# A change to a kernel

A Trainium2 kernel in raw Bass. Each change is traced through the code before it is run; then its result is given, and at the end why.

## The inputs

From the reference program:

~~~python
kernel_name = 'mk_gnn_resnorm_d1_gnn_r64_b99fca'
_drawn_inputs = setup_inputs
def setup_inputs(seed: int=0):
    np.random.seed(seed)
    _w = jnp.asarray
    def _rec_inputs():
        import jax
        import jax.numpy as jnp
        _gk = jax.random.key(seed)
        x = -0.000202 + 1 * jax.random.normal(jax.random.fold_in(_gk, 1), (100000, 128), jnp.float32)
        src = jax.random.randint(jax.random.fold_in(_gk, 2), (25000,), 0, 100000, jnp.int32)
        dst = jnp.minimum((100000 * jax.random.uniform(jax.random.fold_in(_gk, 3), (25000,)) ** 2.0).astype(jnp.int32), 99999)
        _o = jnp.argsort(dst, stable=True)
        src = src[_o]
        dst = dst[_o]
        edge_attr_128 = -5.16925e-05 + 1.00005 * jax.random.normal(jax.random.fold_in(_gk, 11), (25000, 128), jnp.float32)
        edge_weight1 = jax.random.uniform(jax.random.fold_in(_gk, 13), (25000, 1), jnp.float32, 0.0, 0.999999)
        return (x, src, dst, edge_attr_128, edge_weight1)
    x, src, dst, edge_attr_128, edge_weight1 = _rec_inputs()
    def _L0_gnn_setup():
        import jax, jax.numpy as jnp
        import numpy as np
        N_NODES = 50000
        N_EDGES = 12500
        IN_CH = 128
        OUT_CH = 128
        EDGE_DIM = 128
        key = jax.random.key(seed)
        ks = jax.random.split(key, 10)
        x = jax.random.normal(ks[0], (N_NODES, IN_CH), dtype=jnp.float32)
        edge_index = jax.random.randint(ks[1], (2, N_EDGES), 0, N_NODES, dtype=jnp.int64)
        edge_attr = jax.random.normal(ks[2], (N_EDGES, EDGE_DIM), dtype=jnp.float32)
        conf = jax.random.uniform(ks[3], (N_EDGES, 1), dtype=jnp.float32)
        d_in = IN_CH * 2 + EDGE_DIM
        s1 = 1.0 / np.sqrt(d_in)
        s2 = 1.0 / np.sqrt(OUT_CH)
        s3 = 1.0 / np.sqrt(OUT_CH + 1)
        W1 = jax.random.uniform(ks[4], (d_in, OUT_CH), jnp.float32, -s1, s1)
        b1 = jax.random.uniform(ks[5], (OUT_CH,), jnp.float32, -s1, s1)
        W2 = jax.random.uniform(ks[6], (OUT_CH, OUT_CH), jnp.float32, -s2, s2)
        b2 = jax.random.uniform(ks[7], (OUT_CH,), jnp.float32, -s2, s2)
        Wa = jax.random.uniform(ks[8], (OUT_CH + 1, 1), jnp.float32, -s3, s3)
        ba = jax.random.uniform(ks[9], (1,), jnp.float32, -s3, s3)
        return {'x': x, 'edge_index': edge_index, 'edge_attr': edge_attr, 'calibrated_vlm_conf': conf, 'W1': W1, 'b1': b1, 'W2': W2, 'b2': b2, 'Wa': Wa, 'ba': ba}
    _L0_gnn_all = _L0_gnn_setup()
    _L0_gnn_in = {k: v for k, v in _L0_gnn_all.items() if k in ('W1', 'b1', 'W2', 'b2', 'Wa', 'ba')}
    del _L0_gnn_all
    return {'x': x, 'src': src, 'dst': dst, 'edge_attr_128': edge_attr_128, 'edge_weight1': edge_weight1, 'L0_gnn_W1': _L0_gnn_in['W1'], 'L0_gnn_b1': _L0_gnn_in['b1'], 'L0_gnn_W2': _L0_gnn_in['W2'], 'L0_gnn_b2': _L0_gnn_in['b2'], 'L0_gnn_Wa': _L0_gnn_in['Wa'], 'L0_gnn_ba': _L0_gnn_in['ba']}
def setup_inputs(seed=0):
    import zlib
    import numpy as np
    out = dict(_drawn_inputs(seed))
    spreads = {}
    factors = {'edge_weight1': 8.0, 'L0_gnn_b1': 8.0, 'L0_gnn_b2': 3.398, 'L0_gnn_Wa': 8.0}
    for name, (base, spread) in spreads.items():
        noise = np.random.default_rng([zlib.crc32(name.encode()), seed]).standard_normal(out[name].shape)
        drawn = base * np.exp(spread * noise) if base else spread * noise
        out[name] = jnp.asarray(drawn.astype(out[name].dtype))
    for name, factor in factors.items():
        out[name] = (out[name] * factor).astype(out[name].dtype)
    return out
~~~

## The kernel

This version passes the check below. Parts that the changes do not touch are left out, as marked.

~~~python
from contextlib import ExitStack
import concourse.bass as bass
from concourse import mybir
from concourse.alu_op_type import AluOpType as ALU
ACT = mybir.ActivationFunctionType
F32 = mybir.dt.float32
I32 = mybir.dt.int32
AX_X = mybir.AxisListType.X
P = 128
EPS = 1e-5
FAR = 1 << 20
G = 4
SETS = 4
SLOTS = 6
AHEAD = 4
ROWS = 11
STATS = 6
def sizes(n_nodes, n_edges, f):
# ... lines 19 to 22 left out
    assert per_part % ROWS == 0
    chunks = per_part // ROWS
    rest = n_nodes - per_part * P
    return tiles, groups, per_part, chunks, rest
def build(nc, x, src, dstw, attr, conf, W1, b1, W2, b2, Wa, ba, out):
    N, F = x.shape
    T, GROUPS, PER, CHUNKS, REST = sizes(N, src.shape[0] * src.shape[1], F)
    PERQ = [(0, 1), (2,), (3, 4), (5,)]
    ITERS = min(GROUPS // SETS, CHUNKS // SLOTS)
    LAST_GROUPS = range(ITERS * SETS, GROUPS)
    LAST_CHUNKS = range(ITERS * SLOTS, CHUNKS)
    ROOT = float(F) ** 0.5
    ACT_ROWS = 6
    ESTEPS = 2 * G
    SSTEPS = 15
    RSQRT_BITS = 0x5F3759DF
    with ExitStack() as ctx:
        def sb(name, shape, dt=F32):
            return ctx.enter_context(nc.sbuf_tensor(name, shape, dt))
        def psum(name, shape):
            return ctx.enter_context(nc.psum_tensor(name, shape, F32))
        def sem(name):
            return ctx.enter_context(nc.semaphore(name))
        def sems(name, n):
            return [sem(f"{name}{i}") for i in range(n)]
        ident = sb("ident", [P, P])
        ones_row = sb("ones_row", [1, P])
        w1 = sb("w1", [P, 3, F])
        b1_col = sb("b1_col", [P, 1])
        w2x = sb("w2x", [P, F + 1])
        w2_turned = sb("w2_turned", [P, P])
        b2x = sb("b2x", [1, F + 1])
        b2_col = sb("b2_col", [P, 1])
        wa_col = sb("wa_col", [P, 1])
        wa_conf = sb("wa_conf", [P, 1])
        ba_one = sb("ba_one", [1, 1])
        src_idx = sb("src_idx", [P, T], I32)
        dst_win = sb("dst_win", [P, T + 2], I32)
        dst_f = sb("dst_f", [P, T + 2])
        gather_idx = sb("gather_idx", [P, GROUPS, 2 * G], I32)
        keep = sb("keep", [P, T])
        is_head = sb("is_head", [P, T])
        skip = sb("skip", [P, T])
# ... lines 66 to 71 stand in the diff
        attr_in = sb("attr_in", [P, SETS, G, F])
        turned = sb("turned", [P, 3, G * P])
        hid = sb("hid", [P, G * P])
        logit = sb("logit", [P, G])
        weight = sb("weight", [P, G])
        gated = sb("gated", [P, SETS, G, F])
        acc = sb("acc", [P, 2, G, F])
        head = sb("head", [P, F])
        e_stats = sb("e_stats", [P, G, STATS])
# ... lines 81 to 86 stand in the diff
        rest_in = sb("rest_in", [P, F])
        rest_fix = sb("rest_fix", [P, F])
        match = sb("match", [P, P])
# ... lines 90 to 95 stand in the diff
        misc_ps = psum("misc_ps", [P, 512])
        def msg(j):
            return msg_ps[:, j // 2, (j % 2) * 256:(j % 2) * 256 + F + 1]
        consts_in = sem("consts_in")
        edges_in = sem("edges_in")
        pool_const = sem("pool_const")
        w2_in_ps = sem("w2_in_ps")
        w2_turned_ok = sem("w2_turned_ok")
        wa_in_ps = sem("wa_in_ps")
        w2_ready = sem("w2_ready")
        lin_ready = sem("lin_ready")
        prep = sem("prep")
        idx_ready = sems("idx_ready", SETS)
        gathered = sems("gathered", SETS)
        attr_landed = sems("attr_landed", SETS)
        turned_ps_ready = sem("turned_ps_ready")
        turned_ready = sem("turned_ready")
        hid_ps_ready = sem("hid_ps_ready")
        hid_ready = sem("hid_ready")
        msg_ready = sem("msg_ready")
        logit_ready = sem("logit_ready")
        weight_ready = sem("weight_ready")
        gated_ready = sem("gated_ready")
        edge_step = sem("edge_step")
        rows_free = sems("rows_free", SETS)
        x_landed = sems("x_landed", SLOTS)
        node_stat = sem("node_stat")
        node_step = sem("node_step")
        scale_ready = sems("scale_ready", SLOTS)
        act_normed = sems("act_normed", SLOTS)
        dve_normed = sems("dve_normed", SLOTS)
        stored = sems("stored", SLOTS)
        rest_landed = sem("rest_landed")
        rest_normed = sem("rest_normed")
        rest_stored = sem("rest_stored")
        e_stat = sem("e_stat")
        e_scale = sems("e_scale", SETS)
        final_step = sem("final_step")
        rest_step = sem("rest_step")
        rest_scale = sem("rest_scale")
        fix_step = sem("fix_step")
        ridx_ready = sems("ridx_ready", SETS)
        out_ready = sems("out_ready", SETS)
        scattered = sems("scattered", SETS)
        fix_idx_ready = sem("fix_idx_ready")
        fix_gathered = sem("fix_gathered")
        first_ps = sem("first_ps")
        match_ready = sem("match_ready")
# ... lines 144 to 150 stand in the diff
        def chunk_of(view, c):
            return view[:, bass.ds(c * ROWS, ROWS), :]
        def tiles_of(t, g, n=G):
            return t[:, bass.ds(g * G, n)]
        @block.sync
        def _(sp):
            for dst, source in ((src_idx[:], src), (dst_win[:], dstw), (logit_lin[:], conf)):
                sp.dma_start(dst, source).then_inc(edges_in, 16)
            consts = [
                (w1[:], W1.rearrange("(c k) o -> k c o", c=3)),
                (b1_col[:], b1.rearrange("(o u) -> o u", u=1)),
                (w2x[:, 0:F], W2),
                (b2x[0:1, 0:F], b2.rearrange("(u o) -> u o", u=1)),
                (b2_col[:], b2.rearrange("(o u) -> o u", u=1)),
                (wa_col[:], Wa[0:F, :]),
                (wa_conf[:], Wa[F:F + 1, :].partition_broadcast(P)),
                (ba_one[:], ba.rearrange("(u o) -> u o", u=1)),
            ]
            for dst, source in consts:
                sp.dma_start(dst, source).then_inc(consts_in, 16)
            def load_nodes(c, u):
                sp.dma_start(nodes[:, u], chunk_of(x_main, c)).then_inc(x_landed[u], 16)
            def load_attr(g, s):
                sp.dma_start(attr_in[:, s], tiles_of(attr_rows, g)).then_inc(attr_landed[s], 16)
            def store_nodes(c, u, it):
# ... lines 176 to 198 stand in the diff
                    sp.wait_ge(turned_ps_ready, 3 * (g + 1))
                    load_attr(g + SETS, s)
                cs = [LAST_CHUNKS[g - LAST_GROUPS[0]]] if g - LAST_GROUPS[0] < len(LAST_CHUNKS) else []
                for c in cs:
                    if c + AHEAD < CHUNKS:
                        u2 = (c + AHEAD) % SLOTS
# ... lines 205 to 212 stand in the diff
            pool.memset(ones_row[:], 1.0).then_inc(pool_const, 1)
# ... lines 214 to 226 stand in the diff
                    pool.indirect_dma_start(
                        out=rows[:, s, j, :], out_offset=None, in_=x[:, :],
                        in_offset=bass.IndirectOffsetOnAxis(ap=idx_slot[:, s, j:j + 1], axis=0),
                    ).then_inc(gathered[s], 16)
            for s in range(SETS):
                pool.sem_inc(rows_free[s], 1)
            with pool.Fori(1, ITERS + 1) as nth:
                for s in range(SETS):
                    gather(nth, s)
            for g in LAST_GROUPS:
                gather(g // SETS + 1, g % SETS)
            pool.wait_ge(fix_idx_ready, 1)
            pool.indirect_dma_start(
                out=rest_fix[:, :], out_offset=None, in_=x[:, :],
                in_offset=bass.IndirectOffsetOnAxis(ap=fix_idx[:, 0:1], axis=0),
            ).then_inc(fix_gathered, 16)
            for u in range(SLOTS):
# ... lines 244 to 250 stand in the diff
                    pool.indirect_dma_start(
                        out=out[:, :], out_offset=bass.IndirectOffsetOnAxis(ap=ridx_slot[:, s, j:j + 1], axis=0),
                        in_=gated[:, s, j, :], in_offset=None, bounds_check=N - 1, oob_is_err=False,
                    ).then_inc(scattered[s], 16)
            with pool.Fori(1, GROUPS // SETS + 1) as nth:
                for s in range(SETS):
                    scatter(nth, s)
            for g in range(GROUPS // SETS * SETS, GROUPS):
                scatter(g // SETS + 1, g % SETS)
            pool.wait_ge(fix_ready, 1)
            pool.indirect_dma_start(
                out=out[:, :], out_offset=bass.IndirectOffsetOnAxis(ap=fix_idx[:, 1:2], axis=0),
                in_=rest_in[:, :], in_offset=None, bounds_check=N - 1, oob_is_err=False,
            ).then_inc(fix_scattered, 16)
# ... lines 265 to 288 stand in the diff
            def norm(u, it):
                act.wait_ge(scale_ready[u], 2 * (it + 1))
                for r in range(ACT_ROWS):
                    last = act.activation(nodes[:, u, r, :], nodes[:, u, r, :], ACT.Identity,
                                          scale=n_sc[:, u, 6, r:r + 1], bias=n_sc[:, u, 7, r:r + 1])
                last.then_inc(act_normed[u], 1)
            def quarter(g, g_it, s, c_it, us):
                edges(g, g_it, s)
                for u in us[:1]:
                    norm(u, c_it)
# ... lines 299 to 325 stand in the diff
            pe.matmul(misc_ps[:, 256:257], w2_turned[:], wa_col[:], start=True, stop=True)
            pe.matmul(misc_ps[0:1, 260:261], b2_col[:], wa_col[:], start=True, stop=True).then_inc(wa_in_ps, 1)
            def group(g, g_it, s):
                pe.wait_ge(gathered[s], 16 * 2 * G * (g_it + 1))
                for c in range(3):
# ... lines 331 to 354 stand in the diff
                group(g, g // SETS, g % SETS)
            pe.wait_ge(prep, 1)
            pe.matmul(misc_ps[:, 0:P], dst_f[:, 1:2].to_broadcast([P, P]), ident[:], start=True,
                      stop=True).then_inc(first_ps, 1)
            pe.wait_ge(match_ready, 1)
            lg = LAST_GROUPS[-1]
# ... lines 361 to 366 stand in the diff
            def step(ins):
                done[0] += 1
                ins.then_inc(prep, 1)
            def settle():
                dve.wait_ge(prep, done[0])
            dve.wait_ge(edges_in, 16 * 3)
            d, before, after = dst_f[:, 1:T + 1], dst_f[:, 0:T], dst_f[:, 2:T + 2]
            step(dve.tensor_copy(dst_f[:], dst_win[:]))
            step(dve.tensor_copy(gather_idx[:, :, 0:G], src_idx[:].rearrange("p (g j) -> p g j", j=G)))
            settle()
            step(dve.tensor_scalar(gather_idx[:, :, G:2 * G], dst_f[:, 1:T + 1].rearrange("p (g j) -> p g j", j=G),
                                   float(N - 1), None, ALU.min))
            settle()
            for s in range(SETS):
                dve.tensor_copy(idx_slot[:, s], gather_idx[:, s]).then_inc(idx_ready[s], 1)
# ... lines 382 to 389 stand in the diff
            first, last_, prev, nxt = dst_f[:, 1:2], dst_f[:, T:T + 1], dst_f[:, 0:1], dst_f[:, T + 1:T + 2]
            step(dve.tensor_tensor(small[:, 0:1], first, prev, ALU.is_equal))
            step(dve.tensor_tensor(small[:, 1:2], first, last_, ALU.is_equal))
            step(dve.tensor_tensor(small[:, 2:3], nxt, last_, ALU.is_equal))
            settle()
            step(dve.tensor_tensor(small[:, 3:4], small[:, 1:2], small[:, 2:3], ALU.mult))
            settle()
            step(dve.tensor_scalar(small[:, 4:5], small[:, 3:4], -1.0, 1.0, ALU.mult, ALU.add))
            settle()
            step(dve.tensor_tensor(small[:, 5:6], small[:, 4:5], small[:, 0:1], ALU.mult))
            settle()
            step(dve.tensor_scalar(small[:, 6:7], small[:, 5:6], -float(FAR), float(FAR), ALU.mult, ALU.add))
            settle()
            step(dve.tensor_tensor(fix_idx[:, 1:2], small[:, 6:7], first, ALU.add))
            settle()
            dve.tensor_copy(fix_idx[:, 0:1], first).then_inc(fix_idx_ready, 1)
            dve.wait_ge(consts_in, 16 * 8)
            step(dve.tensor_scalar(logit_lin[:], logit_lin[:], wa_conf[:, 0:1], None, ALU.mult))
            dve.wait_ge(w2_in_ps, 1)
            dve.tensor_copy(w2_turned[:], misc_ps[:, 0:P]).then_inc(w2_turned_ok, 1)
            dve.wait_ge(wa_in_ps, 1)
# ... lines 411 to 417 stand in the diff
                n = [0]
                def then(ins, wait=True):
                    n[0] += 1
                    ins.then_inc(sem_, 1)
                    if wait:
                        dve.wait_ge(sem_, base + n[0])
                then(dve.tensor_tensor(mean2, mean_e, mean_o, ALU.add), False)
                then(dve.tensor_tensor(apart, mean_e, mean_o, ALU.subtract), False)
                then(dve.tensor_tensor(v, m2_e, m2_o, ALU.add))
                then(dve.scalar_tensor_tensor(a, apart, F / 4.0, apart, ALU.mult, ALU.mult))
                then(dve.scalar_tensor_tensor(v, v, F * EPS, a, ALU.add, ALU.add))
                then(dve.tensor_scalar(y.bitcast(I32), v.bitcast(I32), -0.5, float(RSQRT_BITS), ALU.mult, ALU.add))
                for three in (3.0, 12.0, 768.0):
                    then(dve.tensor_tensor(a, y, y, ALU.mult))
                    then(dve.tensor_tensor(a, a, v, ALU.mult))
                    then(dve.scalar_tensor_tensor(y, a, -three, y, ALU.add, ALU.mult))
                dve.tensor_scalar(sc[:, 6], y, -ROOT / 8192, None, ALU.mult).then_inc(final, 1)
                dve.scalar_tensor_tensor(sc[:, 7], mean2, 0.5 * ROOT / 8192, y, ALU.mult, ALU.mult).then_inc(final, 1)
                assert n[0] == SSTEPS
            def node_stats(c, u, it):
                dve.wait_ge(x_landed[u], 16 * (it + 1))
                for r in range(ROWS):
                    last = dve.bn_stats(n_stats[:, r, :], nodes[:, u, r, :])
                last.then_inc(node_stat, 1)
                dve.wait_ge(node_stat, c + 1)
                scales(n_stats[:], n_sc[:, u], node_step, SSTEPS * c, scale_ready[u])
            def node_norm(u, it):
                dve.wait_ge(scale_ready[u], 2 * (it + 1))
                for r in range(ACT_ROWS, ROWS):
                    last = dve.tensor_scalar(nodes[:, u, r, :], nodes[:, u, r, :], n_sc[:, u, 6, r:r + 1],
                                             n_sc[:, u, 7, r:r + 1], ALU.mult, ALU.add)
                last.then_inc(dve_normed[u], 1)
            def turn(g, g_it, s, more_idx):
                dve.wait_ge(gathered[s], 16 * 2 * G * (g_it + 1))
                if more_idx:
                    dve.tensor_copy(idx_slot[:, s], gather_idx[:, bass.ds(g + SETS, 1), :].rearrange("p u j -> p (u j)")
# ... lines 454 to 465 stand in the diff
                    prev_acc = acc[:, b, j - 1, :] if j else acc[:, 1 - b, G - 1, :]
                    if j:
                        dve.wait_ge(edge_step, base + 2 * j)
                    dve.scalar_tensor_tensor(acc[:, b, j, :], prev_acc, keep[:, bass.ds(g * G + j, 1)],
                                             gated[:, s, j, :], ALU.mult, ALU.add).then_inc(edge_step, 1)
                    dve.scalar_tensor_tensor(head[:], gated[:, s, j, :], is_head[:, bass.ds(g * G + j, 1)],
                                             head[:], ALU.mult, ALU.add).then_inc(edge_step, 1)
                dve.wait_ge(edge_step, base + 2 * G)
                dve.tensor_tensor(tiles_of(stash, g), acc[:, b], rows[:, s, G:2 * G, :], ALU.add
                                  ).then_inc(rows_free[s], 1)
            def quarter(g, g_it, s, c0, c_it, us, more_idx):
                turn(g, g_it, s, more_idx)
                for u in us:
                    node_stats(c0 + u, u, c_it)
                logits(g)
# ... lines 481 to 487 stand in the diff
                cs = [LAST_CHUNKS[i]] if i < len(LAST_CHUNKS) else []
                c_it = cs[0] // SLOTS if cs else 0
                quarter(g, g // SETS, g % SETS, c_it * SLOTS, c_it, [c % SLOTS for c in cs], g + SETS < GROUPS)
            dve.wait_ge(rest_landed, 16)
            dve.bn_stats(r_stats[0:REST, :], rest_in[0:REST, :]).then_inc(rest_step, 1)
            dve.wait_ge(rest_step, 1)
            scales(r_stats[0:REST].rearrange("p (u k) -> p u k", u=1), r_sc[0:REST], rest_step, 1, rest_scale)
            dve.wait_ge(rest_scale, 2)
# ... lines 496 to 508 stand in the diff
            for s in range(SETS):
                finish(s, 0, s)
            dve.wait_ge(first_ps, 1)
            dve.tensor_scalar(match[:], misc_ps[:, 0:P], last_, None, ALU.is_equal).then_inc(fix_step, 1)
            dve.wait_ge(fix_step, 1)
            dve.tensor_tensor(match[:], match[:], upper[:], ALU.mult).then_inc(match_ready, 1)
            dve.wait_ge(fix_gathered, 16)
            dve.tensor_tensor(rest_fix[:], rest_fix[:], head[:], ALU.add).then_inc(fix_step, 1)
            dve.wait_ge(fix_step, 2)
            dve.wait_ge(tails_ps, 1)
            dve.tensor_tensor(rest_fix[:], rest_fix[:], misc_ps[:, 0:P], ALU.add).then_inc(fix_step, 1)
            dve.wait_ge(fix_step, 3)
            dve.wait_ge(rest_normed, 1)
            dve.bn_stats(r_stats[:, :], rest_fix[:, :]).then_inc(rest_step, 1)
            dve.wait_ge(rest_step, SSTEPS + 2)
            scales(r_stats[:].rearrange("p (u k) -> p u k", u=1), r_sc[:], rest_step, SSTEPS + 2, rest_scale)
            dve.wait_ge(rest_scale, 4)
            dve.wait_ge(rest_stored, 16)
            dve.tensor_scalar(rest_in[:], rest_fix[:], r_sc[:, 6, :], r_sc[:, 7, :],
                              ALU.mult, ALU.add).then_inc(fix_ready, 1)
            with dve.Fori(1, GROUPS // SETS) as it:
                for s in range(SETS):
# ... lines 531 to 536 stand in the diff
    import concourse.bacc as bacc
    from concourse.bass_utils import run_bass_kernel_spmd
    N, F = x.shape
    E = src.shape[0]
    T = -(-E // (P * G)) * G
    fill = P * T - E
    dst = np.ascontiguousarray(dst)
    line = np.concatenate([np.full(1, -1, dst.dtype), dst, np.full(fill + 1, N, dst.dtype)])
    arrays = {
        "x": np.ascontiguousarray(x),
        "src": np.concatenate([src, np.zeros(fill, dst.dtype)]).reshape(P, T),
        "dst_window": np.ascontiguousarray(np.lib.stride_tricks.sliding_window_view(line, T + 2)[::T]),
        "edge_attr": np.concatenate([edge_attr_128, np.zeros((fill, F), np.float32)]),
        "edge_weight": np.concatenate([edge_weight1, np.zeros((fill, 1), np.float32)]).reshape(P, T),
        "W1": np.ascontiguousarray(L0_gnn_W1), "b1": np.ascontiguousarray(L0_gnn_b1),
# ... lines 552 to 555 left out
    args = [nc.dram_tensor(n, a.shape, mybir.dt.from_np(a.dtype), kind="ExternalInput").ap()
            for n, a in arrays.items()]
    out = nc.dram_tensor("out", (N, F), F32, kind="ExternalOutput").ap()
# ... lines 559 to 561 left out
~~~

## The check

Each version is built for the chip and then run in the instruction-level simulator with its race detector on. The run must end, and the outputs must be finite and agree with the reference within bounds. A version can fail by a data race, a semaphore race, a deadlock, NaN or inf, wrong values, a read of memory that it has not written, or a refusal by the build. The simulator fills memory that was never written with NaN and refuses most reads of bytes that still belong to an earlier tile. The race detector takes semaphore waits and drains, with what follows from them, as order. Queue order serves between TensorE's matmuls and transposes, except in the row-tile case below; on another engine it does not order a compute instruction's write after an earlier compute instruction's read, whatever the distance. It also counts as data races, when nothing orders them, two engines on one PSUM bank and 32-partition quadrant, reads included; two matmuls from different row tiles of one tiling mode into one bank and quadrant; and two Pool instructions in which different Q7 cores both read or both write the same 16 partitions, the cores being counted from each operand's start partition. A wait on an engine's compute instruction covers its earlier compute instructions. Most reads of SBUF or PSUM bytes last written under another tensor's name are refused, padding included.

## Change 1, to the kernel above

~~~diff
--- before.py
+++ after.py
@@ -66,6 +66,10 @@
         row_idx = sb("row_idx", [P, T], I32)
         logit_lin = sb("logit_lin", [P, T])
         small = sb("small", [P, 16])
+        falls = sb("falls", [P, T + 1])
+        fall_sum = sb("fall_sum", [P, 1])
+        ones_col = sb("ones_col", [P, 1])
+        unsorted = sb("unsorted", [1, 1], I32)
         fix_idx = sb("fix_idx", [P, 2], I32)
         idx_slot = sb("idx_slot", [P, SETS, 2 * G], I32)
         rows = sb("rows", [P, SETS, 2 * G, F])
@@ -81,6 +85,11 @@
         e_sc = sb("e_sc", [P, SETS, 8, G])
         stash = sb("stash", [P, T, F])
         ridx_slot = sb("ridx_slot", [P, SETS, G], I32)
+        any_dst = sb("any_dst", [P, 1])
+        any_later = sb("any_later", [P, 1])
+        any_get = sb("any_get", [P, 1], I32)
+        any_put = sb("any_put", [P, 1], I32)
+        any_zero = sb("any_zero", [P, ROWS * F])
         nodes = sb("nodes", [P, SLOTS, ROWS, F])
         n_stats = sb("n_stats", [P, ROWS, STATS])
         n_sc = sb("n_sc", [P, SLOTS, 8, ROWS])
@@ -90,6 +99,8 @@
         upper = sb("upper", [P, P])
         r_stats = sb("r_stats", [P, STATS])
         r_sc = sb("r_sc", [P, 8, 1])
+        messages = nc.dram_tensor("messages", (P, T, F), F32, kind="Internal").ap()
+        sums_by_node = nc.dram_tensor("sums_by_node", (N, F), F32, kind="Internal").ap()
         turn_ps = psum("turn_ps", [P, 3, G * P])
         hid_ps = psum("hid_ps", [P, G * P])
         msg_ps = psum("msg_ps", [P, 2, 512])
@@ -144,7 +155,32 @@
         tails_ps = sem("tails_ps")
         fix_ready = sem("fix_ready")
         fix_scattered = sem("fix_scattered")
+        saved = sems("saved", SETS)
+        fall_ready = sem("fall_ready")
+        fall_ps = sem("fall_ps")
+        flag_ready = sem("flag_ready")
+        any_start = sem("any_start")
+        any_zeroed = sem("any_zeroed")
+        any_cleared = sem("any_cleared")
+        any_loaded = sem("any_loaded")
+        any_dst_ready = sem("any_dst_ready")
+        any_dst_ps = sem("any_dst_ps")
+        any_same_step = sem("any_same_step")
+        any_same_ready = sem("any_same_ready")
+        any_sum_ps = sem("any_sum_ps")
+        any_got = sem("any_got")
+        any_new = sem("any_new")
+        any_put_done = sem("any_put_done")
+        all_idx_ready = sem("all_idx_ready")
+        all_got = sem("all_got")
+        all_step = sem("all_step")
+        all_scale = sem("all_scale")
+        all_ready = sem("all_ready")
+        all_written = sem("all_written")
         block = ctx.enter_context(nc.Block())
+        def wait(eng, semaphore, value):
+            if not (isinstance(value, int) and value <= 0):
+                eng.wait_ge(semaphore, value)
         attr_rows = attr.rearrange("(p t) f -> p t f", p=P)
         x_main = x[0:PER * P].rearrange("(p r) f -> p r f", p=P)
         out_main = out[0:PER * P].rearrange("(p r) f -> p r f", p=P)
@@ -176,23 +212,27 @@
                 sp.wait_ge(act_normed[u], it + 1)
                 sp.wait_ge(dve_normed[u], it + 1)
                 sp.dma_start(chunk_of(out_main, c), nodes[:, u]).then_inc(stored[u], 16)
-            def quarter(it, s, us, more_attr, more_nodes):
-                if more_attr:
-                    sp.wait_ge(turned_ps_ready, 3 * (it * SETS + s + 1))
-                    load_attr(it * SETS + s + SETS, s)
+            def save_messages(g, nth, s):
+                sp.wait_ge(gated_ready, G * (g + 1))
+                sp.dma_start(tiles_of(messages, g), gated[:, s]).then_inc(saved[s], 16)
+            def quarter(it, s, us):
+                sp.wait_ge(turned_ps_ready, 3 * (it * SETS + s + 1))
+                load_attr(it * SETS + s + SETS, s)
                 for u in us:
-                    if more_nodes:
-                        u2 = (u + AHEAD) % SLOTS
-                        sp.wait_ge(stored[u2], 16 * (it + 1) if u + AHEAD >= SLOTS else 16 * it)
-                        load_nodes(it * SLOTS + u + AHEAD, u2)
+                    u2 = (u + AHEAD) % SLOTS
+                    wait(sp, stored[u2], 16 * (it + 1) if u + AHEAD >= SLOTS else 16 * it)
+                    load_nodes(it * SLOTS + u + AHEAD, u2)
                     store_nodes(it * SLOTS + u, u, it)
+                save_messages(it * SETS + s, it + 1, s)
             for c in range(AHEAD):
                 load_attr(c, c)
                 load_nodes(c, c)
             sp.dma_start(rest_in[0:REST, :], x[PER * P:N, :]).then_inc(rest_landed, 16)
-            with sp.Fori(0, ITERS) as it:
-                for s in range(SETS):
-                    quarter(it, s, PERQ[s], True, True)
+            for s in range(SETS):
+                quarter(0, s, PERQ[s])
+            with sp.Fori(1, ITERS) as it:
+                for s in range(SETS):
+                    quarter(it, s, PERQ[s])
             for g in LAST_GROUPS:
                 it, s = g // SETS, g % SETS
                 if g + SETS < GROUPS:
@@ -205,8 +245,25 @@
                         sp.wait_ge(stored[u2], 16 * ((c + AHEAD) // SLOTS))
                         load_nodes(c + AHEAD, u2)
                     store_nodes(c, c % SLOTS, c // SLOTS)
+                save_messages(g, it + 1, s)
             sp.wait_ge(rest_normed, 1)
             sp.dma_start(out[PER * P:N, :], rest_in[0:REST, :]).then_inc(rest_stored, 16)
+            def sort_out(sp):
+                sp.wait_ge(any_start, 1)
+                sp.wait_ge(any_zeroed, 1)
+                zeros = any_zero[:].rearrange("p (r f) -> p r f", f=F)
+                sums_main = sums_by_node[0:PER * P].rearrange("(p r) f -> p r f", p=P)
+                with sp.Fori(0, CHUNKS) as c:
+                    sp.dma_start(chunk_of(sums_main, c), zeros).then_inc(any_cleared, 16)
+                sp.dma_start(sums_by_node[PER * P:N, :], any_zero[0:REST, 0:F]).then_inc(any_cleared, 16)
+                with sp.Fori(1, T + 1) as nth:
+                    sp.wait_ge(any_start, nth)
+                    sp.dma_start(gated[:, 0, 0, :], messages[:, bass.ds(nth - 1, 1), :].rearrange("p u f -> p (u f)")
+                                 ).then_inc(any_loaded, 16)
+            sp.wait_ge(flag_ready, 1)
+            with sp.If(sp.value_load(unsorted[0:1, 0:1], min_val=0, max_val=1) > 0):
+                sort_out(sp)
+            sp.nop()
         @block.gpsimd
         def _(pool):
             pool.memset(ident[:], 0.0).then_inc(pool_const, 1)
@@ -214,13 +271,14 @@
             pool.memset(head[:], 0.0).then_inc(pool_const, 1)
             pool.memset(acc[:], 0.0).then_inc(pool_const, 1)
             pool.memset(upper[:], 1.0).then_inc(pool_const, 1)
-            pool.wait_ge(pool_const, 5)
+            pool.memset(ones_col[:], 1.0).then_inc(pool_const, 1)
+            pool.wait_ge(pool_const, 6)
             pool.affine_select(out=upper[:], in_=upper[:], compare_op=ALU.is_gt, fill=0.0, base=0,
                                pattern=[[1, P]], channel_multiplier=-1).then_inc(pool_const, 1)
             pool.affine_select(out=ident[:], in_=ident[:], compare_op=ALU.not_equal, fill=1.0, base=0,
                                pattern=[[-1, P]], channel_multiplier=1).then_inc(pool_const, 1)
             def gather(nth, s):
-                pool.wait_ge(pool_const, 7)
+                pool.wait_ge(pool_const, 8)
                 pool.wait_ge(idx_ready[s], nth)
                 pool.wait_ge(rows_free[s], nth)
                 for j in range(2 * G):
@@ -244,7 +302,7 @@
                 pool.wait_ge(stored[u], 16 * len(range(u, CHUNKS, SLOTS)))
             pool.wait_ge(rest_stored, 16)
             def scatter(nth, s):
-                pool.wait_ge(pool_const, 7)
+                pool.wait_ge(pool_const, 8)
                 pool.wait_ge(out_ready[s], nth)
                 pool.wait_ge(ridx_ready[s], nth)
                 for j in range(G):
@@ -265,24 +323,60 @@
             for s in range(SETS):
                 pool.wait_ge(scattered[s], 16 * G * len(range(s, GROUPS, SETS)))
             pool.wait_ge(fix_scattered, 16)
+            def get(to, table, idx, semaphore):
+                pool.indirect_dma_start(
+                    out=to, out_offset=None, in_=table[:, :],
+                    in_offset=bass.IndirectOffsetOnAxis(ap=idx, axis=0)).then_inc(semaphore, 16)
+            def put(table, idx, rows_, semaphore):
+                pool.indirect_dma_start(
+                    out=table[:, :], out_offset=bass.IndirectOffsetOnAxis(ap=idx, axis=0),
+                    in_=rows_, in_offset=None, bounds_check=N - 1, oob_is_err=False).then_inc(semaphore, 16)
+            def sort_out():
+                for s in range(SETS):
+                    pool.wait_ge(saved[s], 16 * len(range(s, GROUPS, SETS)))
+                pool.sem_inc(any_start, 1)
+                pool.wait_ge(any_cleared, 16 * (CHUNKS + 1))
+                with pool.Fori(1, T + 1) as nth:
+                    pool.wait_ge(pool_const, 8)
+                    pool.wait_ge(any_same_ready, nth)
+                    get(rows[:, 0, 0, :], sums_by_node, any_get[:, 0:1], any_got)
+                    pool.wait_ge(pool_const, 8)
+                    pool.wait_ge(any_new, nth)
+                    put(sums_by_node, any_put[:, 0:1], rows[:, 0, 1, :], any_put_done)
+                    pool.wait_ge(any_put_done, nth * 16)
+                    pool.sem_inc(any_start, 1)
+                with pool.Fori(1, T + 1) as nth:
+                    pool.wait_ge(pool_const, 8)
+                    pool.wait_ge(all_idx_ready, nth)
+                    get(rows[:, 0, 0, :], sums_by_node, any_get[:, 0:1], all_got)
+                    get(rows[:, 0, 1, :], x, any_get[:, 0:1], all_got)
+                    pool.wait_ge(pool_const, 8)
+                    pool.wait_ge(all_ready, nth)
+                    put(out, any_put[:, 0:1], rows[:, 0, 3, :], all_written)
+                pool.wait_ge(all_written, 16 * T)
+            pool.wait_ge(flag_ready, 1)
+            with pool.If(pool.value_load(unsorted[0:1, 0:1], min_val=0, max_val=1) > 0):
+                sort_out()
+            pool.nop()
         @block.scalar
         def _(act):
             def edges(g, g_it, s):
                 for c in range(3):
                     act.wait_ge(turned_ps_ready, g * 3 + c + 1)
                     if c == 0:
-                        act.wait_ge(hid_ps_ready, g)
+                        wait(act, hid_ps_ready, g)
                     act.activation(turned[:, c], turn_ps[:, c], ACT.Copy).then_inc(turned_ready, 1)
                 act.wait_ge(hid_ps_ready, g + 1)
-                act.wait_ge(msg_ready, g)
+                wait(act, msg_ready, g)
                 act.wait_ge(consts_in, 16 * 8)
                 act.activation(hid[:], hid_ps[:], ACT.Relu, bias=b1_col[:, 0:1]).then_inc(hid_ready, 1)
             def gates(g, g_it, s):
                 act.wait_ge(logit_ready, g + 1)
-                act.wait_ge(gated_ready, G * g)
+                wait(act, gated_ready, G * g)
                 act.activation(weight[:], logit[:], ACT.Sigmoid).then_inc(weight_ready, 1)
                 act.wait_ge(weight_ready, g + 1)
-                act.wait_ge(rows_free[s], g_it + 1)
+                wait(act, rows_free[s], g_it + 1)
+                wait(act, saved[s], 16 * g_it)
                 for j in range(G):
                     act.activation(gated[:, s, j, :], msg(j)[:, 0:F], ACT.Copy,
                                    scale=weight[:, j:j + 1]).then_inc(gated_ready, 1)
@@ -299,27 +393,33 @@
                 gates(g, g_it, s)
                 for u in us[1:]:
                     norm(u, c_it)
-            with act.Fori(0, ITERS) as it:
+            for s in range(SETS):
+                quarter(s, 0, s, 0, PERQ[s])
+            with act.Fori(1, ITERS) as it:
                 for s in range(SETS):
                     quarter(it * SETS + s, it, s, it, PERQ[s])
             for i, g in enumerate(LAST_GROUPS):
                 cs = [LAST_CHUNKS[i]] if i < len(LAST_CHUNKS) else []
                 quarter(g, g // SETS, g % SETS, cs[0] // SLOTS if cs else 0, [c % SLOTS for c in cs])
             def fetch(g, g_it, s):
-                act.wait_ge(scattered[s], 16 * G * g_it)
+                wait(act, scattered[s], 16 * G * g_it)
                 act.wait_ge(e_scale[s], 2 * (g_it + 1))
                 for j in range(G):
                     last = act.activation(gated[:, s, j, :], stash[:, bass.ds(g * G + j, 1), :].rearrange("p u f -> p (u f)"),
                                           ACT.Identity, scale=e_sc[:, s, 6, j:j + 1], bias=e_sc[:, s, 7, j:j + 1])
                 last.then_inc(out_ready[s], 1)
-            with act.Fori(0, GROUPS // SETS) as it:
+            for s in range(SETS):
+                act.wait_ge(saved[s], 16 * len(range(s, GROUPS, SETS)))
+            for s in range(SETS):
+                fetch(s, 0, s)
+            with act.Fori(1, GROUPS // SETS) as it:
                 for s in range(SETS):
                     fetch(it * SETS + s, it, s)
             for g in range(GROUPS // SETS * SETS, GROUPS):
                 fetch(g, g // SETS, g % SETS)
         @block.tensor
         def _(pe):
-            pe.wait_ge(pool_const, 7)
+            pe.wait_ge(pool_const, 8)
             pe.wait_ge(consts_in, 16 * 8)
             pe.transpose(misc_ps[:, 0:P], w2x[:, 0:F], ident[:]).then_inc(w2_in_ps, 1)
             pe.wait_ge(w2_turned_ok, 1)
@@ -331,24 +431,26 @@
                     if c == 2:
                         pe.wait_ge(attr_landed[s], 16 * (g_it + 1))
                     if c == 0:
-                        pe.wait_ge(turned_ready, 3 * g)
+                        wait(pe, turned_ready, 3 * g)
                     for j in range(G):
                         tile = attr_in[:, s, j, :] if c == 2 else rows[:, s, c * G + j, :]
                         last = pe.transpose(turn_ps[:, c, j * P:(j + 1) * P], tile, ident[:])
                     last.then_inc(turned_ps_ready, 1)
-                pe.wait_ge(hid_ready, g)
+                wait(pe, hid_ready, g)
                 pe.wait_ge(turned_ready, 3 * g + 3)
                 for c in range(3):
                     last = pe.matmul(hid_ps[:], w1[:, c, :], turned[:, c, :], start=(c == 0), stop=(c == 2))
                 last.then_inc(hid_ps_ready, 1)
                 pe.wait_ge(hid_ready, g + 1)
-                pe.wait_ge(gated_ready, G * g)
+                wait(pe, gated_ready, G * g)
                 pe.wait_ge(w2_ready, 2)
                 for j in range(G):
                     pe.matmul(msg(j), hid[:, j * P:(j + 1) * P], w2x[:], start=True, stop=False)
                     last = pe.matmul(msg(j), ones_row[:], b2x[:], start=False, stop=True)
                 last.then_inc(msg_ready, 1)
-            with pe.Fori(0, ITERS) as it:
+            for s in range(SETS):
+                group(s, 0, s)
+            with pe.Fori(1, ITERS) as it:
                 for s in range(SETS):
                     group(it * SETS + s, it, s)
             for g in LAST_GROUPS:
@@ -361,6 +463,23 @@
             pe.wait_ge(edge_step, ESTEPS * (lg + 1))
             pe.matmul(misc_ps[:, 0:P], match[:], acc[:, lg % 2, G - 1, :], start=True,
                       stop=True).then_inc(tails_ps, 1)
+            pe.wait_ge(fall_ready, 1)
+            pe.wait_ge(hid_ready, GROUPS)
+            pe.matmul(hid_ps[0:1, 300:301], fall_sum[:], ones_col[:], start=True, stop=True).then_inc(fall_ps, 1)
+            def sort_out():
+                pe.wait_ge(fix_ready, 1)
+                with pe.Fori(1, T + 1) as nth:
+                    pe.wait_ge(any_dst_ready, nth)
+                    pe.matmul(misc_ps[:, 0:P], any_dst[:, 0:1].to_broadcast([P, P]), ident[:], start=True,
+                              stop=True).then_inc(any_dst_ps, 1)
+                    pe.wait_ge(any_same_ready, nth)
+                    pe.wait_ge(any_loaded, nth * 16)
+                    pe.matmul(hid_ps[:, 0:P], match[:], gated[:, 0, 0, :], start=True,
+                              stop=True).then_inc(any_sum_ps, 1)
+            pe.wait_ge(flag_ready, 1)
+            with pe.If(pe.value_load(unsorted[0:1, 0:1], min_val=0, max_val=1) > 0):
+                sort_out()
+            pe.nop()
         @block.vector
         def _(dve):
             done = [0]
@@ -382,8 +501,10 @@
             step(dve.tensor_tensor(keep[:], d, before, ALU.is_equal))
             step(dve.tensor_scalar(is_head[:], d, dst_f[:, 0:1], None, ALU.is_equal))
             step(dve.tensor_tensor(skip[:], d, after, ALU.is_equal))
+            step(dve.tensor_tensor(falls[:], dst_f[:, 0:T + 1], dst_f[:, 1:T + 2], ALU.is_gt))
             settle()
             step(dve.memset(keep[:, 0:1], 0.0))
+            dve.tensor_reduce(fall_sum[:], falls[:], AX_X, ALU.add).then_inc(fall_ready, 1)
             step(dve.tensor_tensor(skip[:], skip[:], is_head[:], ALU.add))
             settle()
             step(dve.scalar_tensor_tensor(row_idx[:], skip[:], float(FAR), d, ALU.mult, ALU.add))
@@ -411,7 +532,7 @@
             dve.tensor_copy(w2x[:, F:F + 1], misc_ps[:, 256:257]).then_inc(w2_ready, 1)
             dve.tensor_tensor(b2x[0:1, F:F + 1], misc_ps[0:1, 260:261], ba_one[:], ALU.add).then_inc(w2_ready, 1)
             settle()
-            dve.wait_ge(pool_const, 7)
+            dve.wait_ge(pool_const, 8)
             def scales(st, sc, sem_, base, final):
                 mean_e, m2_e, mean_o, m2_o = (st[:, :, k] for k in (1, 2, 4, 5))
                 mean2, apart, v, y, a = (sc[:, k] for k in range(5))
@@ -454,12 +575,13 @@
                                     ).then_inc(idx_ready[s], 1)
             def logits(g):
                 dve.wait_ge(msg_ready, g + 1)
-                dve.wait_ge(weight_ready, g)
+                wait(dve, weight_ready, g)
                 dve.tensor_tensor(logit[:].rearrange("p (a b) -> p a b", a=2), msg_ps[:, :, F:512:256],
                                   tiles_of(logit_lin, g).rearrange("p (a b) -> p a b", a=2),
                                   ALU.add).then_inc(logit_ready, 1)
             def sums(g, g_it, s):
                 base = ESTEPS * g
+                wait(dve, edge_step, base)
                 b = s % 2
                 dve.wait_ge(gated_ready, G * g + G)
                 for j in range(G):
@@ -481,7 +603,9 @@
                 for u in us:
                     node_norm(u, c_it)
                 sums(g, g_it, s)
-            with dve.Fori(0, ITERS) as it:
+            for s in range(SETS):
+                quarter(s, 0, s, 0, 0, PERQ[s], True)
+            with dve.Fori(1, ITERS) as it:
                 for s in range(SETS):
                     quarter(it * SETS + s, it, s, it * SLOTS, it, PERQ[s], True)
             for i, g in enumerate(LAST_GROUPS):
@@ -496,13 +620,13 @@
             dve.tensor_scalar(rest_in[0:REST, :], rest_in[0:REST, :], r_sc[0:REST, 6, :], r_sc[0:REST, 7, :],
                               ALU.mult, ALU.add).then_inc(rest_normed, 1)
             def finish(g, g_it, s):
-                dve.wait_ge(scattered[s], 16 * G * g_it)
+                wait(dve, scattered[s], 16 * G * g_it)
                 dve.tensor_copy(ridx_slot[:, s], tiles_of(row_idx, g)).then_inc(ridx_ready[s], 1)
                 for j in range(G):
                     last = dve.bn_stats(e_stats[:, j, :], stash[:, bass.ds(g * G + j, 1), :].rearrange("p u f -> p (u f)"))
                 last.then_inc(e_stat, 1)
                 dve.wait_ge(e_stat, g + 1)
-                dve.wait_ge(out_ready[s], g_it)
+                wait(dve, out_ready[s], g_it)
                 scales(e_stats[:], e_sc[:, s], final_step, SSTEPS * g, e_scale[s])
             for s in range(SETS):
                 dve.wait_ge(rows_free[s], 1 + len(range(s, GROUPS, SETS)))
@@ -531,6 +655,53 @@
                     finish(it * SETS + s, it, s)
             for g in range(GROUPS // SETS * SETS, GROUPS):
                 finish(g, g // SETS, g % SETS)
+            dve.wait_ge(fall_ps, 1)
+            dve.tensor_scalar(unsorted[:], hid_ps[0:1, 300:301], 1.0, None, ALU.min).then_inc(flag_ready, 1)
+            def sort_out():
+                dve.wait_ge(any_start, 1)
+                dve.memset(any_zero[:], 0.0).then_inc(any_zeroed, 1)
+                with dve.Fori(1, T + 1) as nth:
+                    dve.wait_ge(any_start, nth)
+                    dst_of = dst_f[:, bass.ds(nth, 1)]
+                    dve.tensor_copy(any_dst[:], dst_of).then_inc(any_dst_ready, 1)
+                    dve.tensor_scalar(any_get[:], dst_of, float(N - 1), None, ALU.min).then_inc(any_same_step, 1)
+                    dve.wait_ge(any_dst_ready, nth)
+                    dve.wait_ge(any_dst_ps, nth)
+                    dve.tensor_scalar(match[:], misc_ps[:, 0:P], any_dst[:, 0:1], None, ALU.is_equal
+                                      ).then_inc(any_same_step, 1)
+                    dve.wait_ge(any_same_step, nth * 5 - 3)
+                    dve.tensor_tensor(rest_in[:], match[:], upper[:], ALU.mult).then_inc(any_same_step, 1)
+                    dve.wait_ge(any_same_step, nth * 5 - 2)
+                    dve.tensor_reduce(any_later[:], rest_in[:], AX_X, ALU.add).then_inc(any_same_step, 1)
+                    dve.wait_ge(any_same_step, nth * 5 - 1)
+                    dve.scalar_tensor_tensor(any_put[:], any_later[:], float(FAR), any_dst[:], ALU.mult, ALU.add
+                                             ).then_inc(any_same_step, 1)
+                    dve.wait_ge(any_same_step, nth * 5)
+                    dve.tensor_copy(row_idx[:, bass.ds(nth - 1, 1)], any_put[:]).then_inc(any_same_ready, 1)
+                    dve.wait_ge(any_got, nth * 16)
+                    dve.wait_ge(any_sum_ps, nth)
+                    dve.tensor_tensor(rows[:, 0, 1, :], rows[:, 0, 0, :], hid_ps[:, 0:P], ALU.add).then_inc(any_new, 1)
+                dve.wait_ge(any_start, T + 1)
+                with dve.Fori(1, T + 1) as nth:
+                    wait(dve, all_written, (nth - 1) * 16)
+                    dve.tensor_scalar(any_get[:], dst_f[:, bass.ds(nth, 1)], float(N - 1), None, ALU.min
+                                      ).then_inc(all_step, 1)
+                    dve.wait_ge(all_step, nth * (SSTEPS + 3) - (SSTEPS + 2))
+                    dve.tensor_copy(any_put[:], row_idx[:, bass.ds(nth - 1, 1)]).then_inc(all_idx_ready, 1)
+                    dve.wait_ge(all_got, nth * 32)
+                    dve.tensor_tensor(rows[:, 0, 2, :], rows[:, 0, 0, :], rows[:, 0, 1, :], ALU.add).then_inc(all_step, 1)
+                    dve.wait_ge(all_step, nth * (SSTEPS + 3) - (SSTEPS + 1))
+                    dve.bn_stats(r_stats[:], rows[:, 0, 2, :]).then_inc(all_step, 1)
+                    dve.wait_ge(all_step, nth * (SSTEPS + 3) - SSTEPS)
+                    scales(r_stats[:].rearrange("p (u k) -> p u k", u=1), r_sc[:], all_step,
+                           nth * (SSTEPS + 3) - SSTEPS, all_scale)
+                    dve.wait_ge(all_scale, nth * 2)
+                    dve.tensor_scalar(rows[:, 0, 3, :], rows[:, 0, 2, :], r_sc[:, 6, :], r_sc[:, 7, :],
+                                      ALU.mult, ALU.add).then_inc(all_ready, 1)
+            dve.wait_ge(flag_ready, 1)
+            with dve.If(dve.value_load(unsorted[0:1, 0:1], min_val=0, max_val=1) > 0):
+                sort_out()
+            dve.engine_nop()
 def kernel(x, src, dst, edge_attr_128, edge_weight1, L0_gnn_W1, L0_gnn_b1, L0_gnn_W2, L0_gnn_b2, L0_gnn_Wa,
            L0_gnn_ba):
     import numpy as np
~~~

### Trace

1. The hunks, in order.
- SBUF names: `falls` [P,T+1], `fall_sum`, `ones_col`, `unsorted` (I32), four `any_*` columns, `any_zero` [P,1408].
- Internal DRAM: `messages` and `sums_by_node`.
- Semaphores: `saved` (4) and 21 single ones. `wait()` drops a wait on a constant ≤ 0.
- SP: `save_messages` per group, first trip peeled, `sort_out` under `If`.
- Pool: `ones_col` memset, `pool_const` totals 6 and 8, `sort_out` under `If`.
- ACT: zero waits dropped, a new wait on `saved[s]`, edge and fetch loops peeled, four waits on `saved` before fetch.
- PE: loop peeled, a 1x1 matmul into `hid_ps[0:1, 300:301]`, `sort_out` under `If`.
- DVE: `falls`, `tensor_reduce`, an `edge_step` wait in `sums`, loop peeled, `unsorted`, `sort_out` under `If`.

2. Sizes. N=100000, E=25000, F=128. T = 49*4 = 196, GROUPS = 49, PER = 781, CHUNKS = 71, REST = 32. ITERS = min(12, 11) = 11. LAST_GROUPS is 44..48 and LAST_CHUNKS is 66..70.

3. Does the space hold? The largest names are `stash` 100352 bytes, `nodes` 33792, `rows` 16384, `attr_in` and `gated` 8192 each, `turned` 6144 and `acc` 4096. With all the small ones the old total is about 197100 bytes per partition. New: 788 for `falls`, 5632 for `any_zero`, some 28 for the columns, about 6450. The sum is about 203500. The Trainium skill's SBUF page gives about 208 KiB usable, 212992 bytes. The margin exceeds 9 KB, so padding of about seventy names fits. Semaphores go from under 100 to about 122, of the 256 on the core, of which some are reserved. No PSUM name is added.

4. Which way do the branches go? `line` is -1, then `dst`, then N. `setup_inputs` sorts `dst` with `argsort`. Each window row p holds line entries p*196 to p*196+197. `falls` compares entry k > entry k+1 for k = 0..196. All pairs are non-decreasing, including -1 to the first and 99999 to 100000, and every value is exact in fp32 below 2^24. So `falls` is 0, its sum is 0, `min(0, 1.0)` is 0, and `unsorted` is int 0. All four `If` bodies are skipped at run time. They still have to build.

5. Is the flag computed from settled bytes? `dst_f` is written by the first `step` and settled before. `falls` is a `step`, followed by `settle()`, so `done[0]` includes it. Then `dve.tensor_reduce(fall_sum[:], falls[:], AX_X, ALU.add).then_inc(fall_ready, 1)` reads it. It reduces along the free axis in fp32. `prep` grows by one at trace time, and `settle` uses the same counter. PE's `wait_ge(prep, 1)` still means the `dst_f` copy.

6. Is the flag matmul safe? It needs `fall_sum` (wait `fall_ready` 1), `ones_col` (PE waited `pool_const` 8) and a quiet `hid_ps`. The last ACT read of `hid_ps` is group 48's Relu, which raises `hid_ready` to 49, and PE waits `hid_ready, GROUPS`. K=128, M=1, N=1, so the output is one element in partition 0 with `start=True`. No other group is open in that bank. DVE reads it after `fall_ps`. No later ACT or PE access to `hid_ps` is executed. The bank conflict question closes at `pe.wait_ge(hid_ready, GROUPS)`.

7. Is the flag read in order? DVE raises `flag_ready` on the instruction that writes `unsorted`. SP, Pool, PE and DVE each wait `flag_ready, 1` before `value_load`. DVE's own read also waits. Nothing rewrites it.

8. Pool counts. Memsets: `ident`, `ones_row`, `head`, `acc`, `upper`, `ones_col`, six in all; wait 6; two `affine_select`; total 8. Gather, scatter, PE and DVE now wait 8, so no printed line waits an intermediate 7.

9. Does saving race with ACT's rewrite of `gated[:, s]`? `save_messages(g, ...)` waits `gated_ready` at 4(g+1), all four gate instructions of g, then reads `gated[:, s]` and adds 16 to `saved[s]`.
- Group 0: `gates` drops its zero waits; nothing precedes it.
- Group 4 (g_it=1, s=0): ACT waits `saved[0]` at 16, which is group 0's save, and `rows_free[0]` at 2, DVE's sums of group 0.
- Group 20 (g_it=5): `saved[0]` 80, five saves.
- Group 48 (g_it=12): 192, the saves of 0,4,...,44.

Save g+4 is issued only after `gated_ready` of g+4, which follows ACT seeing save g complete. So two saves never share `saved[s]` in flight, which is the DMA page's warning about a shared semaphore. It is satisfied.

10. Fetch rewrites `gated` after the edge phase. ACT waits `saved[s]` at 16*13 for s=0 and 16*12 for the others. SP saves 4 + 40 + 5 = 49 groups: s=0 gets 0,4,...,48 = 13, s=1..3 get 12 each. The counts agree, and every save is awaited before kernel end.

11. Can the new SP wait close a cycle? SP in quarter g waits for gates of g only at its end. Gates of g need logits from DVE, so PE's message matmul, attr g (loaded at SP quarter g-4 or in the prologue), the gathers (freed by DVE sums of g-4), node chunks (loaded four chunks earlier), and `saved` of g-4 from an earlier SP quarter. Nothing needed for gates of g is issued by SP after save g. DVE `node_stats` for quarter 1's chunk 2 uses prologue loads 0..3; quarter 2's chunks 3,4 need 4, loaded in SP quarter 0. The order is acyclic. SP's extra delay only postpones loads.

12. Peeled loops. SP first trip: u=0 and 1 drop a zero wait on `stored`; u=2 waits `stored[0]` at 16, chunk 0's store from quarter 0. Later trips run 1..10; the last loads chunk 60+5+4 = 69 and attr 47, both in range. LAST loads chunk 70 and attr 48. ACT, PE and DVE peel s=0..3 with integers and loop from 1 to 11, so 44 groups, the same count. `fetch` peels four and loops 1..11, then group 48: 49. `finish` was already peeled that way, and only its zero waits go.

13. Does a dropped wait leave something unordered? Each was a comparison with 0, always true. The added `wait(dve, edge_step, base)` waits for DVE's own earlier 8g increments, already issued. It only restates the order of the carried `acc` and `head`, which `dve.wait_ge(edge_step, base + 2 * G)` at the end of the group before already gave.

14. The unrun code, for the build. `sort_out` uses one-column indirect DMAs, DMAs of SBUF and DRAM only, matmuls into PSUM, DVE with one PSUM input, and Pool without PSUM. `match` and `rest_in` are [P,P] and [P,F] of 128, so shapes match. `any_zero[0:REST, 0:F]` has 32 rows. `scales` still counts 15 steps. The DMA `messages[:, ds(nth-1,1), :]` flattens to [P,F], like `gated[:, 0, 0, :]`. `all_step` runs 1 + 1 + 1 + 15 = 18 per trip, agreeing with `SSTEPS + 3`. The Trainium skill does not say how `If` or `value_load` is built on PE; the printed lines show nothing illegal.

15. Forecast. The riskiest new access is the save DMA's read of `gated[:, s]` against ACT's next gates; it closes at `wait(act, saved[s], 16 * g_it)`, and against fetch at the four `saved` waits. The output path computes as before and the branches are not taken. What remains is the builder accepting four conditionals and the `tensor_reduce` argument order. A pass is expected.

Verdict before the run: it passes the check (chance of passing: 84 in 100).

### Result

The version passed the check.

## Why change 1 passed

A near version failed with a data race:

~~~text
PsumBankConflict: PSUM bank conflict (core 0): DVE READ(misc_ps) and the earlier PE WRITE(misc_ps) both use PSUM bank 6, partitions 0-31, and nothing orders them: the earlier instruction is PE instruction #1133 and engine DVE is only synchronized with PE instructions through #1132.
Prior Instruction I-1951 :  PE Matmult wait:S[fall_ready]>=1 out=[dt.float32@misc_ps_set+300:[[512, 1], [1, 1]]] in=[dt.float32@ones_col_set:[[1, 128], [1, 1]], dt.float32@fall_sum_set:[[1, 128], [1, 1]]] start_tensor_calc=True stop_tensor_calc=True tile_size=(128, 32) tile_position=(0, 0)  update:S[fall_ps]++1
[cut]
~~~

From that version to this one:

~~~diff
--- before.py
+++ after.py
@@ -465,5 +465,6 @@
                       stop=True).then_inc(tails_ps, 1)
             pe.wait_ge(fall_ready, 1)
-            pe.matmul(misc_ps[0:1, 300:301], fall_sum[:], ones_col[:], start=True, stop=True).then_inc(fall_ps, 1)
+            pe.wait_ge(hid_ready, GROUPS)
+            pe.matmul(hid_ps[0:1, 300:301], fall_sum[:], ones_col[:], start=True, stop=True).then_inc(fall_ps, 1)
             def sort_out():
                 pe.wait_ge(fix_ready, 1)
@@ -656,5 +657,5 @@
                 finish(g, g // SETS, g % SETS)
             dve.wait_ge(fall_ps, 1)
-            dve.tensor_scalar(unsorted[:], misc_ps[0:1, 300:301], 1.0, None, ALU.min).then_inc(flag_ready, 1)
+            dve.tensor_scalar(unsorted[:], hid_ps[0:1, 300:301], 1.0, None, ALU.min).then_inc(flag_ready, 1)
             def sort_out():
                 dve.wait_ge(any_start, 1)
~~~

The place that could most easily have broken is the one-element flag matmul, which needs a PSUM home that no other engine is using. This version writes `hid_ps[0:1, 300:301]`. All ACT reads of `hid_ps` on the executed path are over by then: `pe.wait_ge(hid_ready, GROUPS)` asks for 49, one Relu per group. PE had already waited for 49 through `pe.wait_ge(hid_ready, g + 1)` in the last group, so the explicit wait restates an order. DVE reads the result only after `dve.wait_ge(fall_ps, 1)`.

The near version wrote `misc_ps[0:1, 300:301]`. The message gives that write as PE #1133, in bank 6, and says DVE is synchronized with PE only through #1132. The message cuts off the DVE instruction. It is likely the add of `misc_ps[:, 0:P]` into `rest_fix`, which follows `dve.wait_ge(tails_ps, 1)`; #1132 is then likely the tails matmul. Nothing made the flag matmul wait for that read. Column 300 lies outside columns 0 to 127, but that does not help: the check text and the PSUM page count bank and quadrant, not bytes. Moving the matmul to `hid_ps` removes the pair.

On a chip. No chip run of this version is shown, and a pass in the simulator leaves that open.

The trace in hindsight. The forecast was right. Step 6 decided it: it checked who still uses `hid_ps` and who reads the flag.

Step 3 is false in "padding of about seventy names": the printed SBUF names are 45 old and 9 new, 54. Its conclusion stands, since the byte totals recount to about 203,500.

The pass settles step 15's doubt about "the builder accepting four conditionals" and the `tensor_reduce` arguments. The `sort_out` bodies were built, but with sorted `dst` they were not run.

To carry over. When a change adds a small matmul into an existing PSUM tensor, check every other engine's access to that bank and quadrant, in whatever columns, and find the wait that orders each against the new write.
